# A change to a kernel

A Trainium2 kernel in raw Bass. Each change is traced through the code before it is run; then its result is given, and at the end why.

## The inputs

From the reference program:

~~~python
kernel_name = 'mk_adj_preln_d1_adj_r2_df2ebb'
_drawn_inputs = setup_inputs
def setup_inputs(seed: int=0):
    np.random.seed(seed)
    _w = jnp.asarray
    def _rec_inputs():
        import jax
        import jax.numpy as jnp
        _gk = jax.random.key(seed)
        x = -0.0001538 + 1 * jax.random.normal(jax.random.fold_in(_gk, 1), (32, 256, 384), jnp.float32)
        _a = jax.random.bernoulli(jax.random.fold_in(_gk, 2), 0.0625, (32, 256, 256))
        _a = jnp.logical_or(_a, jnp.eye(256, dtype=bool))
        adj = _a
        return (x, adj)
    x, adj = _rec_inputs()
    def _L0_gnn_setup():
        import jax, jax.numpy as jnp
        import numpy as np
        B, S, H = (4, 1024, 384)
        NUM_HEADS = 6
        HEAD_SIZE = H // NUM_HEADS
        NEG = -9000000000000000.0
        def _heads(x):
            b, s, _ = x.shape
            return x.reshape(b, s, NUM_HEADS, HEAD_SIZE).transpose(0, 2, 1, 3)
        key = jax.random.key(seed)
        ks = jax.random.split(key, 10)
        seq_inputs = jax.random.normal(ks[0], (B, S, H), dtype=jnp.float32)
        gm = jax.random.randint(ks[1], (B, S, S), 0, 2) > 0
        graph_mask = gm | jnp.eye(S, dtype=bool)[None]
        sc = 1.0 / np.sqrt(H)
        Wq = jax.random.normal(ks[2], (H, H), dtype=jnp.float32) * sc
        bq = jnp.zeros((H,), dtype=jnp.float32)
        Wk = jax.random.normal(ks[3], (H, H), dtype=jnp.float32) * sc
        bk = jnp.zeros((H,), dtype=jnp.float32)
        Wv = jax.random.normal(ks[4], (H, H), dtype=jnp.float32) * sc
        bv = jnp.zeros((H,), dtype=jnp.float32)
        Wf = jax.random.normal(ks[5], (H, H), dtype=jnp.float32) * sc
        bf = jnp.zeros((H,), dtype=jnp.float32)
        return {'seq_inputs': seq_inputs, 'Wq': Wq, 'bq': bq, 'Wk': Wk, 'bk': bk, 'Wv': Wv, 'bv': bv, 'Wf': Wf, 'bf': bf, 'graph_mask': graph_mask}
    _L0_gnn_all = _L0_gnn_setup()
    _L0_gnn_in = {k: v for k, v in _L0_gnn_all.items() if k in ('Wq', 'bq', 'Wk', 'bk', 'Wv', 'bv', 'Wf', 'bf')}
    del _L0_gnn_all
    return {'x': x, 'adj': adj, 'L0_gnn_Wq': _L0_gnn_in['Wq'], 'L0_gnn_bq': _L0_gnn_in['bq'], 'L0_gnn_Wk': _L0_gnn_in['Wk'], 'L0_gnn_bk': _L0_gnn_in['bk'], 'L0_gnn_Wv': _L0_gnn_in['Wv'], 'L0_gnn_bv': _L0_gnn_in['bv'], 'L0_gnn_Wf': _L0_gnn_in['Wf'], 'L0_gnn_bf': _L0_gnn_in['bf']}
def setup_inputs(seed=0):
    import zlib
    import numpy as np
    out = dict(_drawn_inputs(seed))
    spreads = {'L0_gnn_bq': (0.0, 0.8),
     'L0_gnn_bk': (0.0, 0.8),
     'L0_gnn_bv': (0.0, 0.1),
     'L0_gnn_bf': (0.0, 0.1)}
    factors = {}
    for name, (base, spread) in spreads.items():
        noise = np.random.default_rng([zlib.crc32(name.encode()), seed]).standard_normal(out[name].shape)
        drawn = base * np.exp(spread * noise) if base else spread * noise
        out[name] = jnp.asarray(drawn.astype(out[name].dtype))
    for name, factor in factors.items():
        out[name] = (out[name] * factor).astype(out[name].dtype)
    return out
~~~

## The kernel

This version passes the check below. Parts that the changes do not touch are left out, as marked.

~~~python
import math
from contextlib import ExitStack
import concourse.bass as bass
from concourse import mybir
F32 = mybir.dt.float32
F16 = mybir.dt.float16
I32 = mybir.dt.int32
ALU = mybir.AluOpType
ACT = mybir.ActivationFunctionType
AX_X = mybir.AxisListType.X
P = 128
HEADS = 6
EPS = 1e-5
NEG = -9000000000000000.0
H_SCALE = 2.0 ** 10
P_SCALE = 2.0 ** 14
P_RAISE = math.log(P_SCALE)
TOP = 2.0 ** 14
LEAST = 2.0 ** -60
LEAST_QK = 2.0 ** -10
W_COL = (0, 1, 4)
EXPONENT = 0x7F800000
WARM_UPS = 22
WARM_UPS_MORE = 14
FAR = 3.0e38
RING = 4
def gnn_attention(nc, x, adj, Wq, bq, Wk, bk, Wv, bv, Wf, bf, out):
    B, S, H = x.shape
    D = H // HEADS
    C = H // P
    QT = S // P
    V1 = D + 1
    UNITS = QT * C
    GROUPS = UNITS // 2
    LAG = 4
    assert D * 2 == P and QT == 2 and C == 3 and B % 2 == 0
    ctx = ExitStack()
    with ctx:
        def sb(name, shape, dt):
            return ctx.enter_context(nc.sbuf_tensor(name, shape, dt))
        def bank(name):
            return ctx.enter_context(nc.psum_tensor(name, [P, 512], F32))
        def sem(name):
            return ctx.enter_context(nc.semaphore(name))
# ... lines 45 to 72 left out
        adj_in = [sb(f"adj_in{p}", [P, QT, S], adj.dtype) for p in range(2)]
        residual = [sb(f"residual{p}", [P, QT, H], F32) for p in range(RING)]
        mask = [sb(f"mask{p}", [P, QT, S], F32) for p in range(2)]
        stats = sb("stats", [P, QT, 6], F32)
        mean_var = sb("mean_var", [P, QT, 2], F32)
        var_s = sb("var_s", [P, QT], F32)
        neg_mean = sb("neg_mean", [P, QT], F32)
        rstd = sb("rstd", [P, QT], F32)
        normed = sb("normed", [P, QT, H], F32)
        h_hi = [sb(f"h_hi{p}", [P, C, S], F16) for p in range(2)]
        h_lo = [sb(f"h_lo{p}", [P, C, S], F16) for p in range(2)]
        qk32 = [sb(f"qk32_{j}", [P, 2, S], F32) for j in range(C)]
        split = [[sb(f"split{p}_{j}", [P, 4, S], F16) for j in range(C)] for p in range(2)]
        v_hi = [sb(f"v_hi{p}", [P, QT, HEADS, V1], F16) for p in range(2)]
        v_lo = [sb(f"v_lo{p}", [P, QT, HEADS, D], F16) for p in range(2)]
        logits = [sb(f"logits{u}", [P, 2, S], F32) for u in range(3)]
        least = [sb(f"least{u}", [P, 2], F32) for u in range(3)]
        raised = [sb(f"raised{u}", [P, 2], F32) for u in range(3)]
        probs = [sb(f"probs{u}", [P, 2, S], F32) for u in range(3)]
        p_rows = [sb(f"p_rows{u}", [P, 2, 2, S], F16) for u in range(UNITS)]
        p_cols = [sb(f"p_cols{u}", [P, 2, 2, QT, P], F16) for u in range(UNITS)]
        inv_sum = [sb(f"inv_sum{t}", [P, HEADS], F32) for t in range(QT)]
        context = [sb(f"context{t}", [P, HEADS, D], F32) for t in range(QT)]
        ct_hi = [sb(f"ct_hi{t}", [P, C, P], F16) for t in range(QT)]
        ct_lo = [sb(f"ct_lo{t}", [P, C, P], F16) for t in range(QT)]
        result = [sb(f"result{t}", [P, H], F32) for t in range(QT)]
        score_bank = [bank("scores0"), bank("scores1")]
# ... lines 100 to 102 left out
        R_HT = ring[0:2]
        R_QK = [ring[0], ring[3], ring[2]]
        R_V = [ring[3], ring[2]]
        R_CT = [ring[1], ring[0]]
        R_OUT = [ring[1], ring[3]]
# ... lines 108 to 129 left out
        moments = sem("moments")
        var_ready = sem("var_ready")
        rstd_ready = sem("rstd_ready")
        norm_ready = sem("norm_ready")
        mask_ready = sem("mask_ready")
        residual_ready = sem("residual_ready")
        ht_ready = sem("ht_ready")
        h_hi_ready = sem("h_hi_ready")
        h_lo_ready = sem("h_lo_ready")
        qk_ready = sem("qk_ready")
        qk32_ready = sem("qk32_ready")
        qk_hi_ready = sem("qk_hi_ready")
        qk_lo_ready = sem("qk_lo_ready")
        v_ready = sem("v_ready")
        v_hi_ready = sem("v_hi_ready")
        v_lo_ready = sem("v_lo_ready")
        scores_ready = sem("scores_ready")
        logits_ready = sem("logits_ready")
        probs_ready = sem("probs_ready")
# ... lines 149 to 159 left out
        ct_lo_ready = sem("ct_lo_ready")
        out_ready = sem("out_ready")
        result_ready = sem("result_ready")
        class Batch:
            def __init__(self, k):
                self.k, self.parity, self.slot = k, k % 2, k % RING
            def __add__(self, n):
                return Batch(self.k + n)
            def exists(self):
                return 0 <= self.k < B
            def count(self, per, extra=0):
                return self.k * per + extra
            def dma_count(self, buffers):
                return (self.k // buffers + 1) * 16
        def wait(eng, s, value):
            if value > 0:
                eng.wait_ge(s, value)
        LAST, PREV = Batch(B - 1), Batch(B - 2)
        last_pt = {4: ring[2], 5: score_bank[0]}
        UP_TO, FROM = slice(0, 2), slice(2, 3)
        def ctx_of(b, t):
            bank = peak_bank if b.k == B - 1 and t == 0 else ctx_bank
            return bank[:, 0:HEADS * V1].rearrange("p (h d) -> p h d", h=HEADS)
        def pair(j):
            return slice(j * P, (j + 1) * P)
        def w_scale(n):
            return f_scale[:, 0:1] if n == 3 else qkv_scale[:, W_COL[n]:W_COL[n] + 1]
        def cycles(cycle):
            for k in range(1, B - 1):
                cycle(Batch(k))
        x_v = x.rearrange("b (t p) h -> b p t h", p=P)
        adj_v = adj.rearrange("b (t p) k -> b p t k", p=P)
        out_v = out.rearrange("b (t p) h -> b t p h", p=P)
        block = ctx.enter_context(nc.Block())
        @block.sync
        def _(sp):
            def load_x(b):
                sp.dma_start(x_in[b.slot][:], x_v[b.k]).then_inc(x_loaded[b.slot], 16)
            def load_adj(b):
                sp.dma_start(adj_in[b.parity][:], adj_v[b.k]).then_inc(adj_loaded[b.parity], 16)
            def store(b, t):
                wait(sp, result_ready, b.count(2, t + 1))
                sp.dma_start(out_v[b.k, t], result[t][:]).then_inc(out_stored[t], 16)
            def transpose_probs(b, u):
                wait(sp, p_lo_ready, b.count(UNITS, u + 1))
                sp.dma_start_transpose(p_cols[u][:].rearrange("p w a s q -> p (w a s) q"),
                                       p_rows[u][:].rearrange("p w a k -> p (w a k)")).then_inc(p_placed[u], 16)
            def load_w(n, W):
                sp.dma_start(w_raw[:, n], W.rearrange("(c p) n -> p c n", p=P)).then_inc(w_in[n], 16)
            def load_w_in_two(n, W, c):
                rows = W.rearrange("(c p) n -> p c n", p=P)
                sp.dma_start(w_raw[:, n, 0:c], rows[:, 0:c]).then_inc(w_in[n], 16)
                sp.dma_start(w_raw[:, n, c:C], rows[:, c:C]).then_inc(w_tail_in, 16)
            load_x(Batch(0))
            load_w(0, Wq)
            load_w_in_two(1, Wk, 2)
            load_w(2, Wv)
# ... lines 217 to 220 left out
            load_adj(Batch(1))
            sp.wait_ge(mask_ready, 2)
            load_adj(Batch(2))
            def cycle(b):
                here, before, front = b.exists(), (b + -1).exists(), (b + 1).exists()
                if before:
                    transpose_probs(b + -1, 4)
                if (b + -2).exists():
                    store(b + -2, 0)
                if before:
                    transpose_probs(b + -1, 5)
                if here:
                    transpose_probs(b, 0)
                if (b + -2).exists():
                    store(b + -2, 1)
                if here and (b + 4).exists():
                    wait(sp, residual_ready, b.count(2, 2))
                    load_x(b + 4)
                if here:
                    transpose_probs(b, 1)
                if here:
                    transpose_probs(b, 2)
                if (b + 3).exists() and front:
                    wait(sp, mask_ready, (b + 1).count(2, 2))
                    load_adj(b + 3)
                if here:
                    transpose_probs(b, 3)
            transpose_probs(Batch(0), 0)
            sp.wait_ge(residual_ready, 2)
            load_x(Batch(4))
            transpose_probs(Batch(0), 1)
            transpose_probs(Batch(0), 2)
            sp.wait_ge(mask_ready, 4)
            load_adj(Batch(3))
            transpose_probs(Batch(0), 3)
            cycles(cycle)
            def store_last(t):
                sp.wait_ge(result_ready, LAST.count(2, t + 1))
                sp.dma_start(out_v[LAST.k, t], normed[:, t]).then_inc(out_stored[t], 16)
            transpose_probs(PREV, 4)
            store(PREV + -1, 0)
            transpose_probs(PREV, 5)
            transpose_probs(LAST, 0)
            store(PREV + -1, 1)
            for u in (1, 2, 3):
# ... lines 266 to 269 left out
            store_last(1)
            for t in range(QT):
                sp.wait_ge(out_stored[t], 16 * (B + 1))
        @block.gpsimd
        def _(pool):
            def normalise(b):
                wait(pool, var_ready, b.count(2, 2))
                pool.tensor_tensor(rstd[:], var_s[:], half[:], ALU.pow).then_inc(rstd_ready, 1)
                pool.wait_ge(rstd_ready, b.count(1, 1))
                wait(pool, ht_ready, b.count(2, 0))
                for t in range(QT):
                    pool.tensor_scalar(normed[:, t], x_in[b.slot][:, t], neg_mean[:, t:t + 1],
                                       rstd[:, t:t + 1], ALU.add, ALU.mult).then_inc(norm_ready, 1)
            def make_mask(b):
                wait(pool, adj_loaded[b.parity], b.dma_count(2))
                wait(pool, logits_ready, (b + -1).count(2 * UNITS, 0))
                for t in range(QT):
                    pool.tensor_scalar(mask[b.parity][:, t], adj_in[b.parity][:, t], -1.0,
                                       mask_scale[:, 0:1], ALU.add, ALU.mult).then_inc(mask_ready, 1)
            def split_lo(b, j):
                wait(pool, qk_hi_ready, b.count(C, j + 1))
                pool.tensor_tensor(split[b.parity][j][:, 0:4:3, :], qk32[j][:], split[b.parity][j][:, 1:3, :],
                                   ALU.subtract).then_inc(qk_lo_ready, 1)
            def add_bias(b):
                wait(pool, x_loaded[b.slot], b.dma_count(RING))
                if (b + -RING).exists():
                    wait(pool, result_ready, (b + -RING).count(2, 2))
                for t in range(QT):
                    pool.tensor_tensor(residual[b.slot][:, t], x_in[b.slot][:, t], bf_full[:],
                                       ALU.add).then_inc(residual_ready, 1)
            def probs_lo(b, u):
                wait(pool, p_hi_ready, b.count(UNITS, u + 1))
                pool.tensor_tensor(p_rows[u][:, 1], probs[u % 3][:], p_rows[u][:, 0],
                                   ALU.subtract).then_inc(p_lo_ready, 1)
            pool.memset(ident[:], 0.0).then_inc(pool_const, 1)
            pool.memset(half[:], -0.5).then_inc(pool_const, 1)
# ... lines 306 to 310 left out
            def chained(count):
                pool.wait_ge(pool_chain, count)
# ... lines 313 to 349 left out
            def cycle(b):
                here, before, front = b.exists(), (b + -1).exists(), (b + 1).exists()
                if before:
                    probs_lo(b + -1, 5)
                if (b + 2).exists():
                    normalise(b + 2)
                if here:
                    probs_lo(b, 0)
                if front:
                    make_mask(b + 1)
                if here:
                    probs_lo(b, 1)
                if front:
                    split_lo(b + 1, 0)
                if here:
                    probs_lo(b, 2)
                if front:
                    split_lo(b + 1, 1)
                if here:
                    probs_lo(b, 3)
                if front:
                    add_bias(b + 1)
                if here:
                    probs_lo(b, 4)
                if front:
                    split_lo(b + 1, 2)
# ... lines 376 to 382 left out
        def _(act):
            def exps(b, u):
                wait(act, p_lo_ready, b.count(UNITS, u - 2))
                wait(act, raised_ready, b.count(UNITS, u + 1))
                for a in range(2):
                    act.activation(probs[u % 3][:, a], logits[u % 3][:, a], ACT.Exp,
                                   bias=raised[u % 3][:, a:a + 1], scale=-1.0).then_inc(probs_ready, 1)
            def probs_hi(b, u):
                wait(act, probs_ready, b.count(2 * UNITS, 2 * u + 2))
                act.activation(p_rows[u][:, 0], probs[u % 3][:], ACT.Copy).then_inc(p_hi_ready, 1)
            def h_hi_part(b):
                for n, (c0, c1, src) in enumerate(((0, 2, R_HT[0]), (2, 3, R_HT[1]))):
                    wait(act, ht_ready, b.count(2, n + 1))
                    act.activation(h_hi[b.parity][:, c0:c1].rearrange("p c s -> p (c s)"),
                                   src[:, 0:(c1 - c0) * S], ACT.Relu).then_inc(h_hi_ready, 1)
            def qk_full(b, j):
                wait(act, qk_ready, b.count(C, j + 1))
                for n in range(2):
                    act.activation(qk32[j][:, n], R_QK[j][:, n * S:(n + 1) * S], ACT.Identity,
                                   bias=qk_bias_s[:, n, j:j + 1], scale=qkv_ratio[:, n:n + 1])\
                       .then_inc(qk32_ready, 1)
            def v_hi_part(b, t):
                wait(act, v_ready, b.count(2, t + 1))
                act.activation(v_hi[b.parity][:, t, :, 0:D], R_V[t][:, 0:H].rearrange("p (h d) -> p h d", d=D),
                               ACT.Copy, scale=qkv_ratio[:, 2:3]).then_inc(v_hi_ready, 1)
            def context_hi(b, t):
                wait(act, ct_ready, b.count(2, t + 1))
                act.activation(ct_hi[t][:].rearrange("p c q -> p (c q)"), R_CT[t][:, 0:H],
                               ACT.Copy).then_inc(ct_hi_ready, 1)
            def weights_hi(n, cols=slice(0, H)):
                act.activation(w_hi[:, n, :, cols], w_raw[:, n, :, cols], ACT.Copy,
                               scale=w_scale(n)).then_inc(w_hi_ready, 1)
            def load_column(dst, src):
                act.dma_start(dst, src.rearrange("(c p) -> p c", p=P),
                              allow_slow_non_contiguous=True).then_inc(small_in, 16)
# ... lines 418 to 441 left out
            act.activation(bf_full[:], ctx_bank[:, 0:H], ACT.Copy).then_inc(bf_ready, 1)
            h_hi_part(Batch(1))
            exps(Batch(0), 0)
            probs_hi(Batch(0), 0)
            v_hi_part(Batch(0), 0)
            exps(Batch(0), 1)
            v_hi_part(Batch(0), 1)
            probs_hi(Batch(0), 1)
            qk_full(Batch(1), 0)
            exps(Batch(0), 2)
            probs_hi(Batch(0), 2)
            qk_full(Batch(1), 1)
            exps(Batch(0), 3)
            probs_hi(Batch(0), 3)
            qk_full(Batch(1), 2)
            exps(Batch(0), 4)
            probs_hi(Batch(0), 4)
            exps(Batch(0), 5)
            probs_hi(Batch(0), 5)
            v_hi_part(Batch(1), 0)
            act.wait_ge(scales_ready, 3)
            weights_hi(3)
            def cycle(b):
                here, before, front = b.exists(), (b + -1).exists(), (b + 1).exists()
                if front:
                    h_hi_part(b + 1)
                if here:
                    exps(b, 0)
                    probs_hi(b, 0)
                if here:
                    v_hi_part(b, 1)
                    exps(b, 1)
                    probs_hi(b, 1)
                if front:
                    qk_full(b + 1, 0)
                if before:
                    context_hi(b + -1, 0)
                if here:
                    exps(b, 2)
                    probs_hi(b, 2)
                if front:
                    qk_full(b + 1, 1)
                if here:
                    exps(b, 3)
                    probs_hi(b, 3)
                if front:
                    qk_full(b + 1, 2)
                if here:
                    exps(b, 4)
                    probs_hi(b, 4)
                if before:
                    context_hi(b + -1, 1)
                if here:
                    exps(b, 5)
                    probs_hi(b, 5)
                if front:
                    v_hi_part(b + 1, 0)
            cycles(cycle)
            def turned_hi(u, nth):
                act.wait_ge(pt_ready, nth)
                act.activation(p_cols[u][:, 0].rearrange("p a s q -> p (a s q)"), last_pt[u][:],
                               ACT.Copy).then_inc(pt_hi_ready, 1)
            def context_hi_last(chunks, nth):
                act.wait_ge(ct_ready, LAST.count(2, nth))
                act.activation(ct_hi[1][:, chunks].rearrange("p c q -> p (c q)"),
                               R_CT[1][:, chunks.start * P:chunks.stop * P], ACT.Copy).then_inc(ct_hi_ready, 1)
# ... lines 508 to 526 left out
        def _(dve):
            chain = [0]
            def step(*instructions):
                for i in instructions:
                    i.then_inc(dve_chain, 1)
                chain[0] += len(instructions)
                dve.wait_ge(dve_chain, chain[0])
            def mask_and_max(b, u):
                t, j = u // C, u % C
                wait(dve, scores_ready, b.count(GROUPS, u // 2 + 1))
                if u == 0:
                    wait(dve, mask_ready, b.count(2, 2))
                wait(dve, probs_ready, b.count(2 * UNITS, 2 * u - 4))
                for a in range(2):
                    dve.tensor_tensor_reduce(
                        out=logits[u % 3][:, a], in0=score_bank[a][:, u % 2 * S:(u % 2 + 1) * S],
                        in1=mask[b.parity][:, t], scale=logit_unscale[:, 0:1], scalar=FAR,
                        op0=ALU.add, op1=ALU.min, accum_out=least[u % 3][:, a:a + 1]).then_inc(logits_ready, 1)
                dve.wait_ge(logits_ready, b.count(2 * UNITS, 2 * u + 2))
                dve.tensor_scalar(raised[u % 3][:], least[u % 3][:], P_RAISE, None, ALU.add).then_inc(raised_ready, 1)
            def h_lo_part(b):
                for n, (c0, c1, src) in enumerate(((0, 2, R_HT[0]), (2, 3, R_HT[1]))):
                    wait(dve, h_hi_ready, b.count(2, n + 1))
                    dve.scalar_tensor_tensor(
                        out=h_lo[b.parity][:, c0:c1].rearrange("p c s -> p (c s)"), in0=src[:, 0:(c1 - c0) * S],
                        scalar=0.0, in1=h_hi[b.parity][:, c0:c1].rearrange("p c s -> p (c s)"),
                        op0=ALU.max, op1=ALU.subtract).then_inc(h_lo_ready, 1)
            def qk_hi_part(b, j):
                wait(dve, qk32_ready, b.count(2 * C, 2 * j + 2))
                dve.tensor_copy(split[b.parity][j][:, 1:3], qk32[j][:]).then_inc(qk_hi_ready, 1)
            def v_lo_part(b, t):
                wait(dve, v_hi_ready, b.count(2, t + 1))
                dve.scalar_tensor_tensor(
                    out=v_lo[b.parity][:, t], in0=R_V[t][:, 0:H].rearrange("p (h d) -> p h d", d=D),
                    scalar=qkv_ratio[:, 2:3], in1=v_hi[b.parity][:, t, :, 0:D],
                    op0=ALU.mult, op1=ALU.subtract).then_inc(v_lo_ready, 1)
            def divide(b, t):
                wait(dve, ctx_ready, b.count(UNITS, C * (t + 1)))
                ctx_ps = ctx_of(b, t)
                dve.reciprocal(inv_sum[t][:], ctx_ps[:, :, D]).then_inc(inv_ready, 1)
                dve.wait_ge(inv_ready, b.count(2, t + 1))
                dve.tensor_tensor(context[t][:], ctx_ps[:, :, 0:D],
                                  inv_sum[t][:].unsqueeze(2).to_broadcast([P, HEADS, D]),
                                  ALU.mult).then_inc(context_ready, 1)
            def context_lo(b, t):
                wait(dve, ct_hi_ready, b.count(2, t + 1))
                dve.tensor_tensor(ct_lo[t][:].rearrange("p c q -> p (c q)"), R_CT[t][:, 0:H],
                                  ct_hi[t][:].rearrange("p c q -> p (c q)"),
                                  ALU.subtract).then_inc(ct_lo_ready, 1)
            def finish(b, t):
                wait(dve, out_ready, b.count(2, t + 1))
                wait(dve, residual_ready, b.count(2, t + 1))
                wait(dve, out_stored[t], b.count(16, 16))
                dve.scalar_tensor_tensor(out=result[t][:], in0=R_OUT[t][:, 0:H], scalar=out_unscale[:, 0:1],
                                         in1=residual[b.slot][:, t], op0=ALU.mult,
                                         op1=ALU.add).then_inc(result_ready, 1)
            def layer_stats(b, parts):
                if 0 in parts:
                    wait(dve, x_loaded[b.slot], b.dma_count(RING))
                for t in parts:
                    dve.bn_stats(out=stats[:, t], in_=x_in[b.slot][:, t]).then_inc(moments, 1)
            def layer_moments(b):
                for t in range(QT):
                    dve.wait_ge(moments, b.count(4, t + 1))
                    dve.bn_aggr(out=mean_var[:, t], in_=stats[:, t]).then_inc(moments, 1)
                dve.wait_ge(moments, b.count(4, 4))
                wait(dve, norm_ready, b.count(2, 0))
                dve.tensor_scalar(var_s[:], mean_var[:, :, 1], EPS, H_SCALE ** -2, ALU.add,
                                  ALU.mult).then_inc(var_ready, 1)
                dve.tensor_scalar(neg_mean[:], mean_var[:, :, 0], -1.0, None,
                                  ALU.mult).then_inc(var_ready, 1)
            def weight_peak(n, out, c0=0, c1=C):
                return dve.tensor_reduce(out, w_raw[:, n, c0:c1].rearrange("p c n -> p (c n)"), AX_X, ALU.max,
                                         apply_absolute_value=True)
            def powers(cols, bounds, scales, unscales, nth):
                step(dve.tensor_scalar(bounds[:, cols].bitcast(I32), bounds[:, cols].bitcast(I32), EXPONENT, None,
                                       ALU.bitwise_and))
                step(dve.tensor_scalar(unscales[:, cols], bounds[:, cols], 1.0 / TOP, None, ALU.mult))
                dve.reciprocal(scales[:, cols], unscales[:, cols]).then_inc(scales_ready, 1)
                dve.wait_ge(scales_ready, nth)
            def join_peaks(spread, cols, nth):
                dve.wait_ge(peaks_spread, nth)
                n = cols.stop - cols.start
                dve.tensor_reduce(peak_all[:, cols], spread[:, 0:n * P].rearrange("p (n q) -> p n q", n=n), AX_X,
                                  ALU.max).then_inc(peaks_joined, 1)
                dve.wait_ge(peaks_joined, nth)
            def weights_lo(n, nth, cols=slice(0, H)):
                dve.wait_ge(w_hi_ready, nth)
                dve.scalar_tensor_tensor(
                    out=w_lo[:, n, :, cols], in0=w_raw[:, n, :, cols], scalar=w_scale(n),
                    in1=w_hi[:, n, :, cols], op0=ALU.mult, op1=ALU.subtract).then_inc(w_lo_ready, 1)
            for t in range(QT):
                dve.sem_inc(out_stored[t], 16)
# ... lines 620 to 633 left out
            step(weight_peak(1, peak_tail[:], 2, 3))
            dve.tensor_tensor(peak[:, 1:2], peak[:, 1:2], peak_tail[:], ALU.max).then_inc(peak_ready, 1)
            join_peaks(peak_bank, slice(0, 4), 1)
            step(dve.tensor_scalar(qkv_bound[:, 0:2], peak_all[:, 0:2], LEAST, None, ALU.max),
# ... lines 638 to 660 left out
            def scale_output():
                join_peaks(peak_bank, slice(5, 6), 3)
                step(dve.tensor_scalar(f_bound[:], peak_all[:, 5:6], LEAST, None, ALU.max))
                powers(slice(0, 1), f_bound, f_scale, f_unscale, 3)
                step(dve.tensor_tensor(out_unscale[:], qkv_unscale[:, 5:6], f_unscale[:], ALU.mult))
# ... lines 666 to 674 left out
            layer_moments(Batch(2))
            mask_and_max(Batch(0), 3)
            qk_hi_part(Batch(1), 0)
            scale_output()
            mask_and_max(Batch(0), 4)
            qk_hi_part(Batch(1), 1)
            layer_stats(Batch(3), (0,))
            qk_hi_part(Batch(1), 2)
            mask_and_max(Batch(0), 5)
            layer_stats(Batch(3), (1,))
            layer_moments(Batch(3))
            def cycle(b):
                here, before, front = b.exists(), (b + -1).exists(), (b + 1).exists()
                if here:
                    mask_and_max(b, 0)
                if before:
                    divide(b + -1, 0)
                if front:
                    h_lo_part(b + 1)
                if here:
                    mask_and_max(b, 1)
                if here:
                    v_lo_part(b, 0)
                    v_lo_part(b, 1)
                if b.k == 1:
                    weights_lo(3, 8)
                if (b + -2).exists():
                    finish(b + -2, 1)
                if here:
                    mask_and_max(b, 2)
                if front:
                    qk_hi_part(b + 1, 0)
                if before:
                    context_lo(b + -1, 0)
                if here:
                    mask_and_max(b, 3)
                if before:
                    divide(b + -1, 1)
                if front:
                    qk_hi_part(b + 1, 1)
                if (b + 3).exists():
                    layer_stats(b + 3, (0,))
                if here:
                    mask_and_max(b, 4)
                if front:
                    qk_hi_part(b + 1, 2)
                if (b + 3).exists():
                    layer_stats(b + 3, (1,))
                    layer_moments(b + 3)
                if here:
                    mask_and_max(b, 5)
                if before:
                    finish(b + -1, 0)
                    context_lo(b + -1, 1)
            cycles(cycle)
            def turned_lo(u, nth):
                dve.wait_ge(pt_hi_ready, nth)
                dve.tensor_tensor(p_cols[u][:, 1].rearrange("p a s q -> p (a s q)"), last_pt[u][:],
                                  p_cols[u][:, 0].rearrange("p a s q -> p (a s q)"),
                                  ALU.subtract).then_inc(pt_lo_ready, 1)
            def divide_last(chunks, units, nth):
                h = slice(2 * chunks.start, 2 * chunks.stop)
                ctx_ps = ctx_of(LAST, 1)
                dve.wait_ge(ctx_ready, LAST.count(UNITS, units))
                dve.reciprocal(inv_sum[1][:, h], ctx_ps[:, h, D]).then_inc(inv_ready, 1)
                dve.wait_ge(inv_ready, LAST.count(2, nth))
                dve.tensor_tensor(context[1][:, h], ctx_ps[:, h, 0:D],
                                  inv_sum[1][:, h].unsqueeze(2).to_broadcast([P, h.stop - h.start, D]),
                                  ALU.mult).then_inc(context_ready, 1)
            def context_lo_last(chunks, nth):
                dve.wait_ge(ct_hi_ready, LAST.count(2, nth))
                dve.tensor_tensor(ct_lo[1][:, chunks].rearrange("p c q -> p (c q)"),
                                  R_CT[1][:, chunks.start * P:chunks.stop * P],
                                  ct_hi[1][:, chunks].rearrange("p c q -> p (c q)"),
                                  ALU.subtract).then_inc(ct_lo_ready, 1)
            def finish_last(t):
                dve.wait_ge(out_ready, LAST.count(2, t + 1))
                dve.wait_ge(residual_ready, LAST.count(2, t + 1))
                dve.scalar_tensor_tensor(out=normed[:, t], in0=R_OUT[t][:, 0:H], scalar=out_unscale[:, 0:1],
                                         in1=residual[LAST.slot][:, t], op0=ALU.mult,
                                         op1=ALU.add).then_inc(result_ready, 1)
            mask_and_max(LAST, 0)
            mask_and_max(LAST, 1)
# ... lines 758 to 781 left out
        def _(pe):
            def three(out_ap, a_hi, a_lo, m_hi, m_lo, first, last):
                pe.matmul(out_ap, a_hi, m_hi, start=first, stop=False)
                pe.matmul(out_ap, a_hi, m_lo, start=False, stop=False)
                return pe.matmul(out_ap, a_lo, m_hi, start=False, stop=last)
            def transpose_h(b):
                for t in range(QT):
                    wait(pe, norm_ready, b.count(2, t + 1))
                for n, (c0, c1, dst) in enumerate(((0, 2, R_HT[0]), (2, 3, R_HT[1]))):
                    if (b + -3).exists():
                        if n == 0:
                            wait(pe, ct_lo_ready, (b + -3).count(2, 2))
                        else:
                            wait(pe, result_ready, (b + -3).count(2, 1))
                    for c in range(c0, c1):
                        for t in range(QT):
                            o = (c - c0) * S + t * P
                            mm = pe.transpose(dst[:, o:o + P], normed[:, t, c * P:(c + 1) * P], ident[:])
                    mm.then_inc(ht_ready, 1)
            def project_qk(b, j, parts=(0, 1)):
                if j == 0:
                    wait(pe, h_lo_ready, b.count(2, 2))
                if j == 1 and (b + -3).exists():
                    wait(pe, result_ready, (b + -3).count(2, 2))
                elif j == 1 and (b + -1).exists():
                    wait(pe, v_lo_ready, (b + -1).count(2, 1))
                if j == 2 and (b + -1).exists():
                    wait(pe, v_lo_ready, (b + -1).count(2, 2))
                for n in parts:
                    if not (b + -1).exists():
                        pe.wait_ge(w_lo_ready, 2 * j + n + 1)
                    for c in range(C):
                        col = pair(j)
                        mm = three(R_QK[j][:, n * S:(n + 1) * S], w_hi[:, n, c, col], w_lo[:, n, c, col],
                                   h_hi[b.parity][:, c], h_lo[b.parity][:, c], c == 0, c == C - 1)
                if 1 in parts:
                    mm.then_inc(qk_ready, 1)
            def project_v(b, t, chunks=range(C)):
                if not (b + -1).exists():
                    pe.wait_ge(w_lo_ready, 7)
                    pe.wait_ge(ones_ready, 2)
                if 0 in chunks:
                    wait(pe, qk32_ready, b.count(2 * C, 4 + 2 * t))
                for c in chunks:
                    tok = slice(t * P, (t + 1) * P)
                    mm = three(R_V[t][:, 0:H], h_hi[b.parity][:, c, tok], h_lo[b.parity][:, c, tok],
                               w_hi[:, 2, c], w_lo[:, 2, c], c == 0, c == C - 1)
                if C - 1 in chunks:
                    mm.then_inc(v_ready, 1)
            def scores(b, g):
                for u in (2 * g, 2 * g + 1):
                    if u < C:
                        wait(pe, qk_hi_ready, b.count(C, u + 1))
                        wait(pe, qk_lo_ready, b.count(C, u + 1))
                wait(pe, logits_ready, b.count(2 * UNITS, 4 * g))
                for u in (2 * g, 2 * g + 1):
                    t, tile = u // C, split[b.parity][u % C]
                    for n, (q, k) in enumerate(((1, 2), (1, 3), (0, 2))):
                        for a in range(2):
                            own = slice(D * a, D * a + D)
                            mm = pe.matmul(score_bank[a][:, u % 2 * S:(u % 2 + 1) * S],
                                           tile[own, q, t * P:(t + 1) * P], tile[own, k],
                                           start=(n == 0), stop=(n == 2))
                mm.then_inc(scores_ready, 1)
            def apply_probs(b, u):
                t, j = u // C, u % C
                ctx_ps = ctx_of(b, t)
                if b.k == B - 1 and u >= 4:
                    pe.wait_ge(pt_lo_ready, u - 3)
                else:
                    wait(pe, p_placed[u], b.count(16, 16))
                if u == 0:
                    wait(pe, v_lo_ready, b.count(2, 2))
                if b.k == B - 1 and u == C:
                    pe.wait_ge(context_ready, b.count(2, 0))
                elif j == 0 and b.k != B - 1:
                    wait(pe, context_ready, b.count(2, t))
                for a in range(2):
                    h = 2 * j + a
                    for s in range(QT):
                        hi, lo = p_cols[u][:, 0, a, s], p_cols[u][:, 1, a, s]
                        vh, vl = v_hi[b.parity][:, s, h], v_lo[b.parity][:, s, h]
                        pe.matmul(ctx_ps[:, h], hi, vh, start=(s == 0), stop=False)
                        pe.matmul(ctx_ps[:, h, 0:D], hi, vl, start=False, stop=False)
                        mm = pe.matmul(ctx_ps[:, h], lo, vh, start=False, stop=(s == QT - 1))
                mm.then_inc(ctx_ready, 1)
            def transpose_context(b, t):
                wait(pe, context_ready, b.count(2, t + 1))
                if t == 0 and (b + -1).exists():
                    wait(pe, result_ready, (b + -1).count(2, 1))
                if t == 1 and (b + 2).exists():
                    wait(pe, qk32_ready, (b + 2).count(2 * C, 2))
                for c in range(C):
                    mm = pe.transpose(R_CT[t][:, c * P:(c + 1) * P],
                                      context[t][:, 2 * c:2 * c + 2].rearrange("p h d -> p (h d)"), ident[:])
                mm.then_inc(ct_ready, 1)
            def project_out(b, t):
                wait(pe, ct_lo_ready, b.count(2, t + 1))
                if t == 1 and (b + 2).exists():
                    wait(pe, v_lo_ready, (b + 2).count(2, 1))
                for c in range(C):
                    mm = three(R_OUT[t][:, 0:H], ct_hi[t][:, c], ct_lo[t][:, c],
                               w_hi[:, 3, c], w_lo[:, 3, c], c == 0, c == C - 1)
                mm.then_inc(out_ready, 1)
            pe.wait_ge(dve_chain, 1)
            for _ in range(WARM_UPS):
                pe.matmul(ring[2][:, 0:P], zeros[:], zeros[:], start=True, stop=True)
            def spread_peaks(bank, cols):
                for n in range(cols.start, cols.stop):
                    o = (n - cols.start) * P
                    mm = pe.transpose(bank[:, o:o + P], peak[:, n:n + 1].to_broadcast([P, P]), ident[:])
                mm.then_inc(peaks_spread, 1)
            pe.wait_ge(pool_const, 4)
            transpose_h(Batch(0))
# ... lines 896 to 909 left out
            for c in range(C):
                mm = pe.matmul(ctx_bank[:, 0:H], bv_wide[:, c], w_raw[:, 3, c], start=False, stop=(c == C - 1))
            mm.then_inc(bias_ps_ready, 1)
            transpose_h(Batch(1))
            project_v(Batch(0), 0)
# ... lines 915 to 928 left out
            def cycle(b):
                here, before, front = b.exists(), (b + -1).exists(), (b + 1).exists()
                def attend(u):
                    if here and u % 2 == 0:
                        scores(b, u // 2)
                    if u < LAG:
                        if before:
                            apply_probs(b + -1, UNITS - LAG + u)
                    elif here:
                        apply_probs(b, u - LAG)
                attend(0)
                if front:
                    transpose_h(b + 1)
                if (b + -2).exists():
                    project_out(b + -2, 1)
                attend(1)
                if front:
                    project_qk(b + 1, 0)
                attend(2)
                if before:
                    transpose_context(b + -1, 0)
                if front:
                    project_qk(b + 1, 1)
                attend(3)
                if front:
                    project_qk(b + 1, 2)
                attend(4)
                if b.k == 1:
                    pe.wait_ge(w_lo_ready, 8)
                if before:
                    project_out(b + -1, 0)
                if front:
                    project_v(b + 1, 0, (0,))
                attend(5)
                if before:
                    transpose_context(b + -1, 1)
                if front:
                    project_v(b + 1, 0, (1, 2))
                    project_v(b + 1, 1)
            cycles(cycle)
            def turn_probs(u):
                if u == 4:
                    pe.wait_ge(v_lo_ready, LAST.count(2, 2))
                else:
                    pe.wait_ge(logits_ready, LAST.count(2 * UNITS, 2 * UNITS))
                for a in range(2):
                    pe.wait_ge(probs_ready, LAST.count(2 * UNITS, 2 * u + a + 1))
                    for n in range(QT):
                        o = (a * QT + n) * P
                        mm = pe.transpose(last_pt[u][:, o:o + P], probs[u % 3][:, a, n * P:(n + 1) * P], ident[:])
                mm.then_inc(pt_ready, 1)
            def transpose_context_last(chunks, nth):
                pe.wait_ge(context_ready, LAST.count(2, nth))
                for c in range(chunks.start, chunks.stop):
                    mm = pe.transpose(R_CT[1][:, c * P:(c + 1) * P],
                                      context[1][:, 2 * c:2 * c + 2].rearrange("p h d -> p (h d)"), ident[:])
                mm.then_inc(ct_ready, 1)
            def project_out_last(chunks, nth):
                pe.wait_ge(ct_lo_ready, LAST.count(2, nth))
                for c in range(chunks.start, chunks.stop):
                    mm = three(R_OUT[1][:, 0:H], ct_hi[1][:, c], ct_lo[1][:, c],
                               w_hi[:, 3, c], w_lo[:, 3, c], c == 0, c == C - 1)
                if chunks.stop == C:
                    mm.then_inc(out_ready, 1)
            scores(LAST, 0)
            apply_probs(PREV, 2)
# ... lines 995 to 1018 left out
_INS = ['x', 'adj', 'L0_gnn_Wq', 'L0_gnn_bq', 'L0_gnn_Wk', 'L0_gnn_bk', 'L0_gnn_Wv', 'L0_gnn_bv',
        'L0_gnn_Wf', 'L0_gnn_bf']
def kernel(**inputs):
# ... lines 1022 to 1027 left out
    for name in _INS:
        a = _np.ascontiguousarray(inputs[name])
        arrays[f"in_{name}_dram"] = a
        args.append(nc.dram_tensor(f"in_{name}_dram", a.shape, _mybir.dt.from_np(a.dtype), kind="ExternalInput").ap())
    args.append(nc.dram_tensor("out_0_dram", inputs['x'].shape, F32, kind="ExternalOutput").ap())
# ... lines 1033 to 1036 left out
~~~

## The check

Each version is built for the chip and then run in the instruction-level simulator with its race detector on. The run must end, and the outputs must be finite and agree with the reference within bounds. A version can fail by a data race, a semaphore race, a deadlock, NaN or inf, wrong values, a read of memory that it has not written, or a refusal by the build. The simulator fills memory that was never written with NaN and refuses most reads of bytes that still belong to an earlier tile.

## Change 1, to the kernel above

~~~diff
--- before.py
+++ after.py
@@ -79,8 +79,8 @@
         neg_mean = sb("neg_mean", [P, QT], F32)
         rstd = sb("rstd", [P, QT], F32)
         normed = sb("normed", [P, QT, H], F32)
-        h_hi = [sb(f"h_hi{p}", [P, C, S], F16) for p in range(2)]
-        h_lo = [sb(f"h_lo{p}", [P, C, S], F16) for p in range(2)]
+        h_rows = sb("h_rows", [P, 2, C, QT, P], F16)
+        h_cols = [sb(f"h_cols{p}", [P, 2, C, S], F16) for p in range(2)]
         qk32 = [sb(f"qk32_{j}", [P, 2, S], F32) for j in range(C)]
         split = [[sb(f"split{p}_{j}", [P, 4, S], F16) for j in range(C)] for p in range(2)]
         v_hi = [sb(f"v_hi{p}", [P, QT, HEADS, V1], F16) for p in range(2)]
@@ -136,6 +136,7 @@
         ht_ready = sem("ht_ready")
         h_hi_ready = sem("h_hi_ready")
         h_lo_ready = sem("h_lo_ready")
+        h_placed = sem("h_placed")
         qk_ready = sem("qk_ready")
         qk32_ready = sem("qk32_ready")
         qk_hi_ready = sem("qk_hi_ready")
@@ -184,6 +185,7 @@
             return slice(j * P, (j + 1) * P)
         def w_scale(n):
             return f_scale[:, 0:1] if n == 3 else qkv_scale[:, W_COL[n]:W_COL[n] + 1]
+        BY_PE = 2
         def cycles(cycle):
             for k in range(1, B - 1):
                 cycle(Batch(k))
@@ -204,6 +206,10 @@
                 wait(sp, p_lo_ready, b.count(UNITS, u + 1))
                 sp.dma_start_transpose(p_cols[u][:].rearrange("p w a s q -> p (w a s) q"),
                                        p_rows[u][:].rearrange("p w a k -> p (w a k)")).then_inc(p_placed[u], 16)
+            def transpose_h(b):
+                wait(sp, h_lo_ready, b.count(2, 2))
+                sp.dma_start_transpose(h_cols[b.parity][:].rearrange("p w c (t k) -> p (w c t) k", k=P),
+                                       h_rows[:].rearrange("p w c t n -> p (w c t n)")).then_inc(h_placed, 16)
             def load_w(n, W):
                 sp.dma_start(w_raw[:, n], W.rearrange("(c p) n -> p c n", p=P)).then_inc(w_in[n], 16)
             def load_w_in_two(n, W, c):
@@ -238,6 +244,8 @@
                     load_x(b + 4)
                 if here:
                     transpose_probs(b, 1)
+                if (b + 2).exists():
+                    transpose_h(b + 2)
                 if here:
                     transpose_probs(b, 2)
                 if (b + 3).exists() and front:
@@ -253,6 +261,7 @@
             sp.wait_ge(mask_ready, 4)
             load_adj(Batch(3))
             transpose_probs(Batch(0), 3)
+            transpose_h(Batch(2))
             cycles(cycle)
             def store_last(t):
                 sp.wait_ge(result_ready, LAST.count(2, t + 1))
@@ -276,7 +285,7 @@
                 wait(pool, var_ready, b.count(2, 2))
                 pool.tensor_tensor(rstd[:], var_s[:], half[:], ALU.pow).then_inc(rstd_ready, 1)
                 pool.wait_ge(rstd_ready, b.count(1, 1))
-                wait(pool, ht_ready, b.count(2, 0))
+                wait(pool, ht_ready if b.k <= BY_PE else h_lo_ready, b.count(2, 0))
                 for t in range(QT):
                     pool.tensor_scalar(normed[:, t], x_in[b.slot][:, t], neg_mean[:, t:t + 1],
                                        rstd[:, t:t + 1], ALU.add, ALU.mult).then_inc(norm_ready, 1)
@@ -393,8 +402,14 @@
             def h_hi_part(b):
                 for n, (c0, c1, src) in enumerate(((0, 2, R_HT[0]), (2, 3, R_HT[1]))):
                     wait(act, ht_ready, b.count(2, n + 1))
-                    act.activation(h_hi[b.parity][:, c0:c1].rearrange("p c s -> p (c s)"),
+                    act.activation(h_cols[b.parity][:, 0, c0:c1].rearrange("p c s -> p (c s)"),
                                    src[:, 0:(c1 - c0) * S], ACT.Relu).then_inc(h_hi_ready, 1)
+            def h_hi_rows(b):
+                wait(act, h_placed, (b.k - BY_PE) * 16)
+                for t in range(QT):
+                    wait(act, norm_ready, b.count(2, t + 1))
+                    act.activation(h_rows[:, 0, :, t], normed[:, t].rearrange("p (c n) -> p c n", n=P),
+                                   ACT.Relu).then_inc(h_hi_ready, 1)
             def qk_full(b, j):
                 wait(act, qk_ready, b.count(C, j + 1))
                 for n in range(2):
@@ -454,6 +469,7 @@
             exps(Batch(0), 3)
             probs_hi(Batch(0), 3)
             qk_full(Batch(1), 2)
+            h_hi_rows(Batch(2))
             exps(Batch(0), 4)
             probs_hi(Batch(0), 4)
             exps(Batch(0), 5)
@@ -463,8 +479,6 @@
             weights_hi(3)
             def cycle(b):
                 here, before, front = b.exists(), (b + -1).exists(), (b + 1).exists()
-                if front:
-                    h_hi_part(b + 1)
                 if here:
                     exps(b, 0)
                     probs_hi(b, 0)
@@ -474,6 +488,8 @@
                     probs_hi(b, 1)
                 if front:
                     qk_full(b + 1, 0)
+                if (b + 2).exists():
+                    h_hi_rows(b + 2)
                 if before:
                     context_hi(b + -1, 0)
                 if here:
@@ -548,9 +564,15 @@
                 for n, (c0, c1, src) in enumerate(((0, 2, R_HT[0]), (2, 3, R_HT[1]))):
                     wait(dve, h_hi_ready, b.count(2, n + 1))
                     dve.scalar_tensor_tensor(
-                        out=h_lo[b.parity][:, c0:c1].rearrange("p c s -> p (c s)"), in0=src[:, 0:(c1 - c0) * S],
-                        scalar=0.0, in1=h_hi[b.parity][:, c0:c1].rearrange("p c s -> p (c s)"),
+                        out=h_cols[b.parity][:, 1, c0:c1].rearrange("p c s -> p (c s)"), in0=src[:, 0:(c1 - c0) * S],
+                        scalar=0.0, in1=h_cols[b.parity][:, 0, c0:c1].rearrange("p c s -> p (c s)"),
                         op0=ALU.max, op1=ALU.subtract).then_inc(h_lo_ready, 1)
+            def h_lo_rows(b):
+                for t in range(QT):
+                    wait(dve, h_hi_ready, b.count(2, t + 1))
+                    dve.scalar_tensor_tensor(
+                        out=h_rows[:, 1, :, t], in0=normed[:, t].rearrange("p (c n) -> p c n", n=P),
+                        scalar=0.0, in1=h_rows[:, 0, :, t], op0=ALU.max, op1=ALU.subtract).then_inc(h_lo_ready, 1)
             def qk_hi_part(b, j):
                 wait(dve, qk32_ready, b.count(2 * C, 2 * j + 2))
                 dve.tensor_copy(split[b.parity][j][:, 1:3], qk32[j][:]).then_inc(qk_hi_ready, 1)
@@ -681,6 +703,7 @@
             layer_stats(Batch(3), (0,))
             qk_hi_part(Batch(1), 2)
             mask_and_max(Batch(0), 5)
+            h_lo_rows(Batch(2))
             layer_stats(Batch(3), (1,))
             layer_moments(Batch(3))
             def cycle(b):
@@ -689,8 +712,6 @@
                     mask_and_max(b, 0)
                 if before:
                     divide(b + -1, 0)
-                if front:
-                    h_lo_part(b + 1)
                 if here:
                     mask_and_max(b, 1)
                 if here:
@@ -706,6 +727,8 @@
                     qk_hi_part(b + 1, 0)
                 if before:
                     context_lo(b + -1, 0)
+                if (b + 2).exists():
+                    h_lo_rows(b + 2)
                 if here:
                     mask_and_max(b, 3)
                 if before:
@@ -788,19 +811,18 @@
                 for t in range(QT):
                     wait(pe, norm_ready, b.count(2, t + 1))
                 for n, (c0, c1, dst) in enumerate(((0, 2, R_HT[0]), (2, 3, R_HT[1]))):
-                    if (b + -3).exists():
-                        if n == 0:
-                            wait(pe, ct_lo_ready, (b + -3).count(2, 2))
-                        else:
-                            wait(pe, result_ready, (b + -3).count(2, 1))
                     for c in range(c0, c1):
                         for t in range(QT):
                             o = (c - c0) * S + t * P
                             mm = pe.transpose(dst[:, o:o + P], normed[:, t, c * P:(c + 1) * P], ident[:])
                     mm.then_inc(ht_ready, 1)
             def project_qk(b, j, parts=(0, 1)):
-                if j == 0:
+                if j == 0 and b.k < BY_PE:
                     wait(pe, h_lo_ready, b.count(2, 2))
+                elif j == 0:
+                    wait(pe, h_placed, (b.k - BY_PE + 1) * 16)
+                if j == 0 and (b + -3).exists():
+                    wait(pe, ct_lo_ready, (b + -3).count(2, 2))
                 if j == 1 and (b + -3).exists():
                     wait(pe, result_ready, (b + -3).count(2, 2))
                 elif j == 1 and (b + -1).exists():
@@ -813,7 +835,7 @@
                     for c in range(C):
                         col = pair(j)
                         mm = three(R_QK[j][:, n * S:(n + 1) * S], w_hi[:, n, c, col], w_lo[:, n, c, col],
-                                   h_hi[b.parity][:, c], h_lo[b.parity][:, c], c == 0, c == C - 1)
+                                   h_cols[b.parity][:, 0, c], h_cols[b.parity][:, 1, c], c == 0, c == C - 1)
                 if 1 in parts:
                     mm.then_inc(qk_ready, 1)
             def project_v(b, t, chunks=range(C)):
@@ -824,7 +846,7 @@
                     wait(pe, qk32_ready, b.count(2 * C, 4 + 2 * t))
                 for c in chunks:
                     tok = slice(t * P, (t + 1) * P)
-                    mm = three(R_V[t][:, 0:H], h_hi[b.parity][:, c, tok], h_lo[b.parity][:, c, tok],
+                    mm = three(R_V[t][:, 0:H], h_cols[b.parity][:, 0, c, tok], h_cols[b.parity][:, 1, c, tok],
                                w_hi[:, 2, c], w_lo[:, 2, c], c == 0, c == C - 1)
                 if C - 1 in chunks:
                     mm.then_inc(v_ready, 1)
@@ -937,8 +959,6 @@
                     elif here:
                         apply_probs(b, u - LAG)
                 attend(0)
-                if front:
-                    transpose_h(b + 1)
                 if (b + -2).exists():
                     project_out(b + -2, 1)
                 attend(1)
~~~

### Trace

1. Hunks in diff order.
- Buffers: `h_hi`, `h_lo` go; `h_rows` [P,2,C,QT,P] (one buffer) and `h_cols` [P,2,C,S] (two) arrive, all F16.
- New semaphore `h_placed`, constant `BY_PE = 2`.
- SP: new `transpose_h`, called for batch 2 before the cycles and for b+2 inside cycle b.
- Pool: `normalise` waits on `h_lo_ready` instead of `ht_ready` above batch 2.
- ACT: `h_hi_part` retargeted to `h_cols`; new `h_hi_rows`, once in the prologue, then per cycle; `h_hi_part(b + 1)` leaves the cycle.
- DVE: the same for `h_lo_part` and `h_lo_rows`.
- PE: `transpose_h` loses its two bank waits and its call in the cycle; `project_qk` waits on `h_placed` and `ct_lo_ready`; the matmuls read `h_cols`.

2. Layout. `h_rows[p,w,c,t,n]` holds h at token t*128+p, feature c*128+n. Flat blocks run (w c t), 2*3*2 = 12 blocks of 128, so the source is [128,1536]. The destination view "p w c (t k) -> p (w c t) k" has strides w 768, c 256, t 128, which merge into a step of 128. Block i of the source, transposed, gives `h_cols[n,w,c,t*128+p]`. The old PE form put token t*128+p at column c*S + t*P + p with feature n on the partition. The two agree. The engine outputs `h_rows[:, 0, :, t]` are [P,3,128], and `normed[:, t]` viewed as "p c n" is [P,3,128]. Every operand is in SBUF from partition 0, and the dtype is 2 bytes with an SBUF destination, issued from SP, as the Trainium skill asks for a DMA transpose (DMA page).

3. Values. `Relu` then `max(normed,0) - h_hi` is the same arithmetic as before the transposition; the F32 PE transpose is only replaced by F16 movement of the two halves. No scale is lost, since `rstd` already carries it.

4. Coverage. Batches 0 and 1 keep the PE path: `transpose_h(Batch(0))` and `(Batch(1))` are printed. Batch 2 comes from the prologue, and cycle k places k+2 up to k = B-3 = 29, which places 31. Cycle 30 finds no batch 32. No batch is missed or placed twice.

5. Counts. `h_hi_ready` and `h_lo_ready` still get two per batch: batch 2 waits for 5, 6. `h_placed` is 16 after batch 2. `project_qk(2,0)` waits (2-2+1)*16 = 16; batch 3 waits 32; batch 31 waits 480. `h_hi_rows(3)` waits 16, the completion of batch 2's read of `h_rows`. Does one semaphore mix two transposes in flight? `h_hi_rows(b)` waits for all earlier placements, `h_lo_rows(b)` follows it, and SP waits for that, so no two overlap.

6. Reuse of `h_rows` and `normed`. The low half is written after `h_hi_ready` count(2,t+1), itself after the `h_placed` wait. `normalise(3)` waits `h_lo_ready` 6, both low parts of batch 2, which implies both ACT reads. `normalise(2)` waits `ht_ready` 4, both PE transposes of batch 1. `finish_last` overwrites `normed`: `out_ready` for the last batch descends from its projections, from `h_placed`, and so from both readers.

7. Reuse of `h_cols`. Cycle b writes parity b%2 for b+2 while batch b's projections read it. On DVE `v_lo_part(b, 0)` and `v_lo_part(b, 1)` stand before `h_lo_rows(b + 2)`. They follow `v_ready`, incremented by the last matmul of `project_v(b,1)`, and the Trainium skill says matmuls complete in program order (TensorE page). SP waits on the later `h_lo_ready`, so the DMA starts after the reads. For batch 2, the preceding `transpose_probs(Batch(0), 3)` descends from `scores(0,1)`; whether that stands after `project_v(0,1)` in the prologue is on lines left out, though all of batch 0's V must precede `apply_probs(0,0)`, which SP does not wait for. `h_lo_rows(2)` is also after `mask_and_max(0,5)`, whose `scores(0,2)` is paired, as in the cycle, with later applies; the deciding prologue lines are left out.

8. Does losing the bank waits expose ring[0]? Its users are `R_QK[0]` and `R_CT[1]`. In cycle b `project_qk(b+1,0)` follows `transpose_context(b-2,1)` of the previous cycle, read by `context_hi` and `context_lo`. The moved wait `ct_lo_ready (b + -3).count(2, 2)` with batch b+1 is exactly (b-2)'s second low part. For b=1 no such context exists; the previous content, `project_qk(1,0)`, was read by `qk_full(1,0)`, and `scores(1,0)`, earlier on PE, waits `qk_hi_ready` for it.

9. ring[1]: `R_HT[1]`, `R_CT[0]`, `R_OUT[0]`. `transpose_context(b-1,0)` itself waits `result_ready (b-2).count(2,1)`, so `finish(b-2,0)` has read the bank. On the first trip the previous readers are `h_hi_part(1)` and `h_lo_part(1)`, before `project_qk(1,0)` by `h_lo_ready` 4. ring[3] and ring[2] keep their own waits.

10. Did the removed `h_hi_part`/`h_lo_part` waits order something else? `p_rows[u]` and `p_cols[u]` are rewritten after scores of batch b: scores(b,0) follows applies 0 and 1 of b-1, scores(b,1) follows 2 and 3, scores(b,2) follows 4 and 5. `context`, `ct_hi` and `qk32` follow PE's earlier reads the same way. No hole there.

11. Deadlock, middle trip b=10. ACT's `h_hi_rows(12)` needs `h_placed` 160, already needed by `project_qk(11,0)` ahead of `qk_full(11,0)`. It needs `norm_ready` 26, from `normalise(12)`, which needs `h_lo_rows(11)` and `layer_moments(12)`, both in DVE cycle 9. DVE's `h_lo_rows(12)` follows `context_lo(9,0)`, whose ACT partner is after `h_hi_rows(12)`. SP blocks on it after probabilities 0 and 1 of batch 10; the PE work DVE needs before it uses probabilities 4 and 5 of batch 9, issued earlier. `layer_moments(13)` needs `normalise(12)`, with no return edge.

12. Prologue: `h_hi_rows(2)` stands before `exps(0,4)` and needs `normalise(2)` on Pool. `layer_moments(2)` precedes `mask_and_max(0,3)`, so its input arrives. Would Pool place `normalise(2)` behind `probs_lo(0,4)`? That would hang; Pool's prologue is left out, and only that placement is harmful.

13. Space: the change adds 3072 bytes per partition, small against a kernel of this size.

14. The riskiest access is the DMA write of `h_cols` over batch b's operands, closed by `v_lo_part(b, 1)` ahead of `h_lo_rows(b + 2)` and SP's `wait(sp, h_lo_ready, b.count(2, 2))`. What remains is the unseen prologue order of steps 7 and 12. No printed line yields a fault, so a pass is forecast.

Verdict before the run: it passes the check (chance of passing: 82 in 100).

### Result

The version passed the check. It also gave the right result on a Trainium2 chip.

## Why change 1 passed

A near version deadlocked:

~~~text
DeadlockException: Deadlock detected!
simulate(): machine quiescent with 45 timeline(s) still parked — deadlock:
  core 0 I-1890: parked on SemWait { wait: SyncWait { sync_type: semaphore, id: 145, ant_name: Some("qk_ready"), wait_mode: sem_ge_imm, wait_value: Some(7), wait_reg: None }, receive_overhead_ns: 8 }
  core 0 I-3862: parked on SemWait { wait: SyncWait { sync_type: semaphore, id: 152, ant_name: Some("scores_ready"), wait_mode: sem_ge_imm, wait_value: Some(5), wait_reg: None }, receive_overhead_ns: 11 }
[cut]
~~~

From that version to this one:

~~~diff
--- before.py
+++ after.py
@@ -262,4 +262,5 @@
             load_adj(Batch(3))
             transpose_probs(Batch(0), 3)
+            transpose_h(Batch(2))
             cycles(cycle)
             def store_last(t):
@@ -469,4 +470,5 @@
             probs_hi(Batch(0), 3)
             qk_full(Batch(1), 2)
+            h_hi_rows(Batch(2))
             exps(Batch(0), 4)
             probs_hi(Batch(0), 4)
@@ -478,6 +480,4 @@
             def cycle(b):
                 here, before, front = b.exists(), (b + -1).exists(), (b + 1).exists()
-                if b.k == 0:
-                    h_hi_part(b + 1)
                 if here:
                     exps(b, 0)
@@ -704,4 +704,5 @@
             qk_hi_part(Batch(1), 2)
             mask_and_max(Batch(0), 5)
+            h_lo_rows(Batch(2))
             layer_stats(Batch(3), (1,))
             layer_moments(Batch(3))
@@ -712,6 +713,4 @@
                 if before:
                     divide(b + -1, 0)
-                if b.k == 0:
-                    h_lo_part(b + 1)
                 if here:
                     mask_and_max(b, 1)
@@ -961,6 +960,4 @@
                         apply_probs(b, u - LAG)
                 attend(0)
-                if b.k == 0:
-                    transpose_h(b + 1)
                 if (b + -2).exists():
                     project_out(b + -2, 1)
~~~

The place most easily broken is the hand-over at batch 2, the first batch past `BY_PE = 2`. `cycles` runs `range(1, B - 1)`, and each cycle places only b+2, so cycle 1 starts with batch 3. Batch 2 is placed only by the prologue's `h_hi_rows(Batch(2))`, `h_lo_rows(Batch(2))` and `transpose_h(Batch(2))`.

The near version lacks these three calls. Its `if b.k == 0` branches never run, because the cycles begin at 1. `project_qk(2, 0)` waits for `h_placed` 16, and nothing gives it: SP's `transpose_h(Batch(3))` needs `h_lo_ready` 8, while `h_hi_rows(Batch(3))` also waits for `h_placed` 16.

The message fits, though the functions behind the two ids are inferred from the values. `qk_ready` 7 is 2*3+1, likely ACT's `qk_full(2, 0)`. `scores_ready` 5 is 1*3+2, likely DVE's `mask_and_max(1, 2)`. On PE, `scores(1, 1)` stands in `attend(2)`, behind `project_qk(2, 0)`.

The deciding rule comes from the code: the wait's first value needs a producer that is issued and is not itself behind the wait. In the passing version, the prologue raises `h_hi_ready` and `h_lo_ready` to 6 and `h_placed` to 16. The message confirms the stall; the chip run confirms the passing version only.

The trace in hindsight. Step 4 decided it: "Batch 2 comes from the prologue", with step 5's value of 16.

Step 7 is false where it says "the deciding prologue lines are left out". The printed ACT prologue has `v_hi_part(Batch(0), 1)`, which waits for `v_ready` 2, ahead of `h_hi_rows(Batch(2))`. `h_lo_rows(Batch(2))` waits for the `h_hi_ready` that this later `h_hi_rows(Batch(2))` raises, and SP's DMA waits for `h_lo_ready`, so batch 0's V reads are over before the DMA.

Step 12 rests on Pool's left-out prologue; "only that placement is harmful" is a guess. The pass settles that open doubt: in this version `normalise(2)` does not stall the prologue. Three smaller slips change no conclusion. Step 8's list of ring[0]'s users leaves out `R_HT[0]`, which batches 0 and 1 still use. Step 10 speaks of PE reads of `qk32`, but PE reads `split`; `qk32` is read by `qk_hi_part` and `split_lo`, and `scores` waits for both. In step 11, the PE work that DVE needs ends at `transpose_context(9, 0)`, which stands before `apply_probs(9, 5)`, so unit 5 is not needed. The other counts recompute.

To carry over. When a loop-carried producer moves to a further look-ahead, check the first batch on the new path: its whole producer chain must be issued, in the prologue or in a trip that the loop makes, and not behind the wait for it; a branch for a trip the loop never makes does not count.
